# A change to a kernel

A Trainium2 kernel in Tile. Each change is traced through the code before it is run; then its result is given, and at the end why.

## The inputs

From the reference program:

~~~python
kernel_name = 'mk_adj_resnorm_d4_adj_512_0ef04c'
~~~

The reference program's inputs, by name, type and shape:

~~~text
x: float32 [128, 64, 512]
adj: float32 [128, 64, 64]
nodemask: bool [128, 64]
L0_gnn_W1: float32 [1024, 512]
L0_gnn_b1: float32 [1024]
L0_gnn_gamma: float32 [1024]
L0_gnn_beta: float32 [1024]
L0_gnn_W2: float32 [512, 1024]
L0_gnn_b2: float32 [512]
L1_gnn_w: float32 [512, 512]
L1_gnn_a: float32 [512]
L2_gnn_W1: float32 [512, 512]
L2_gnn_b1: float32 [512]
L2_gnn_W2: float32 [512, 512]
L2_gnn_b2: float32 [512]
L2_gnn_W3: float32 [512, 512]
L2_gnn_b3: float32 [512]
L3_gnn_W_qkv: float32 [512, 1536]
L3_gnn_W_out: float32 [512, 512]
L3_gnn_b_out: float32 [512]
~~~

## The kernel

This version passes the check below. Parts that the changes do not touch are left out, as marked.

~~~python
from contextlib import ExitStack, nullcontext
import concourse.bass as bass
import concourse.tile as tile
from concourse import mybir
from concourse.masks import make_identity
from concourse._compat import with_exitstack
FP = mybir.dt.float32
U8 = mybir.dt.uint8
AF = mybir.ActivationFunctionType
ALU = mybir.AluOpType
AX = mybir.AxisListType
P = 128
C = 64
D = 512
DH = 1024
HEADS = 8
G = 4
T = G * P
KD = D // P
Q = 256
EPS = 1e-5
BIG = 3.4028234663852886e38
LA = LD = LG = 0.33
B11, B21, B22, T1, T2, T3, T4 = range(7)
ORDER = (B11, T1, T2, B21, T3, B22, T4)
RING = 20
# ... lines 27 to 55 left out
):
    nc = tc.nc
    NT = x.shape[0]
    NPAIR = NT // P
    NGRP = NPAIR // G
    SCALE = 64 ** -0.5
    const = ctx.enter_context(tc.tile_pool(name="const", bufs=1))
    wring = ctx.enter_context(tc.tile_pool(name="wring", bufs=RING))
    xp = ctx.enter_context(tc.tile_pool(name="xp", bufs=3))
    big = ctx.enter_context(tc.tile_pool(name="big", bufs=8))
    sp = ctx.enter_context(tc.tile_pool(name="sp", bufs=3))
    work = ctx.enter_context(tc.tile_pool(name="work", bufs=7))
    grp = ctx.enter_context(tc.tile_pool(name="grp", bufs=2))
    small = ctx.enter_context(tc.tile_pool(name="small", bufs=4))
    dram = ctx.enter_context(tc.tile_pool(name="dram", bufs=1, space=bass.MemoryType.DRAM))
    ps_acc = ctx.enter_context(tc.tile_pool(name="ps_acc", bufs=4, space=bass.MemoryType.PSUM))
    ps_gt = ctx.enter_context(tc.tile_pool(name="ps_gt", bufs=4, space=bass.MemoryType.PSUM))
    ident = const.tile([P, P], FP, name="ident")
    make_identity(nc, ident)
    identc = const.tile([P, C], FP, name="identc")
    nc.vector.tensor_add(identc, ident[:, 0:C], ident[:, C:P])
    bones = const.tile([P, 2, C], FP, name="bones")
# ... lines 78 to 80 left out
    ones = const.tile([P, P], FP, name="ones")
    nc.vector.memset(ones, 1.0)
    eps_t = const.tile([P, 1], FP, name="eps_t")
    nc.vector.memset(eps_t, EPS)
    def load_group(q):
        g0 = q * 2 * G
        atc = grp.tile([P, G, C], FP, name=f"atc_{q}", tag="atc", bufs=3)
        nc.sync.dma_start(out=atc, in_=adjT[g0 : g0 + 2 * G].rearrange("(p g) e i -> (g e) p i", g=2))
        adn = grp.tile([P, G, C], FP, name=f"adn_{q}", tag="adn", bufs=2)
        nc.sync.dma_start(out=adn, in_=adj[g0 : g0 + 2 * G].rearrange("(p g) i e -> (g i) p e", g=2))
        wb = grp.tile([P, G, C], FP, name=f"wb_{q}", tag="wb", bufs=1)
        for h in range(2):
            nc.sync.dma_start(
                out=wb[h * C : (h + 1) * C],
                in_=adj[g0 : g0 + 2 * G, 0, :].rearrange("(p g) e -> g p e", g=2)[h].partition_broadcast(C),
            )
        xg = xp.tile([P, G, D], FP, name=f"x_{q}", tag="x")
        nc.sync.dma_start(
            out=xg, in_=x[q * T : (q + 1) * T, :].rearrange("(p t) d -> t p d", t=P)
        )
        atx = grp.tile([P, 2, C], FP, name=f"atx_{q}", tag="atx", bufs=3)
        for h in range(2):
            nc.sync.dma_start(
                out=atx[h * C : (h + 1) * C],
                in_=adjT[g0 : g0 + 2 * G].rearrange("(a z) e i -> z e a i", z=4)[1 + h],
            )
        return dict(q=q, atc=atc, atx=atx, adn=adn, wb=wb, x=xg)
    first = load_group(0)
    def load_row(src, n, name):
        t = const.tile([P, n], FP, name=name)
        nc.gpsimd.dma_start(out=t, in_=src.partition_broadcast(P))
        return t
    def load_col(src, n, name):
        t = const.tile([P, n], FP, name=name)
        nc.gpsimd.dma_start(out=t, in_=src.rearrange("(c p) -> p c", p=P))
        return t
    b1_bc = load_row(b1, DH, "b1_bc")
    ga_col = load_col(gamma, DH // P, "ga_col")
    be_col = load_col(beta, DH // P, "be_col")
# ... lines 120 to 124 left out
    wa_bc = const.tile([P, D], FP, name="wa_bc")
    bw_bc = const.tile([P, D], FP, name="bw_bc")
    mcol8 = const.tile([P, NPAIR], U8, name="mcol8")
    nc.gpsimd.dma_start(out=mcol8, in_=mask_col)
    mcol = const.tile([P, NPAIR], FP, name="mcol")
    nc.vector.tensor_copy(mcol, mcol8)
    mi8 = const.tile([P, NPAIR], U8, name="mi8")
    nc.gpsimd.dma_start(out=mi8, in_=mask_i)
    mi = const.tile([P, NPAIR], FP, name="mi")
    nc.vector.tensor_copy(mi, mi8)
    class Weight:
        def __init__(self, src, col0, name, halves=1, scaled=False):
            self.src, self.col0, self.name, self.halves, self.scaled = src, col0, name, halves, scaled
            self.kept = []
        def quad_src(self, u, k, n):
            r0, c0 = (u * 2 + k) * 2 * P, self.col0 + n * Q
            return self.src[r0 : r0 + 2 * P, c0 : c0 + Q].rearrange("(c p) n -> p c n", p=P)
        def tile(self, what, q, u):
            return wring.tile([P, 2, Q], FP, name=f"{self.name}{what}_{q}_{u}", tag="wq")
        def load(self, q, what, u):
            t = self.tile(f"w{what}", q, u)
            if what < 3 and not self.scaled:
                k, n = ((0, 0), (1, 0), (1, 1))[what]
                nc.sync.dma_start(out=t, in_=self.quad_src(u, k, n))
            else:
                nc.sync.dma_start(out=t, in_=self.kept[u][what])
            return t
        def load_quads(self):
            quads = []
            for u in range(self.halves):
                b = {}
                for k, n in ((0, 0), (0, 1), (1, 1), (1, 0)):
                    b[k, n] = self.tile(f"b{k}{n}", 0, u)
                    nc.sync.dma_start(out=b[k, n], in_=self.quad_src(u, k, n))
                quads.append(b)
            return quads
        def make(self, quads):
            got = [[None] * self.halves for _ in range(7)]
            if self.scaled:
                beta_times(quads)
            for u, b in enumerate(quads):
                if self.scaled:
                    for (k, n), t in b.items():
                        c0 = (u * 2 + k) * 2
                        g2 = ga_col[:, c0 : c0 + 2].unsqueeze(2).to_broadcast([P, 2, Q])
                        nc.vector.tensor_mul(t, t, g2)
                t1, t2, t3, t4 = (self.tile(f"t{n}", 0, u) for n in range(1, 5))
                nc.vector.tensor_sub(t1, b[0, 1], b[0, 0])
                nc.vector.tensor_sub(t2, b[1, 1], t1)
                nc.vector.tensor_sub(t3, b[1, 1], b[0, 1])
                nc.vector.tensor_sub(t4, b[1, 0], t2)
                made = {T1: t1, T2: t2, T3: t3, T4: t4}
                whole = {B11: b[0, 0], B21: b[1, 0], B22: b[1, 1]}
                kept = {}
                for what, t in (whole | made if self.scaled else made).items():
                    kept[what] = dram.tile([P, 2, Q], FP, name=f"{self.name}k{what}_{u}", tag=f"{self.name}k{what}_{u}")
                    nc.sync.dma_start(out=kept[what], in_=t)
                self.kept.append(kept)
                for what, t in (whole | made).items():
                    got[what][u] = t
            return got
    def beta_times(quads):
        bb = sp.tile([P, DH // P, P], FP, name="bb", tag="s")
        nc.vector.tensor_copy(bb, be_col.unsqueeze(2).to_broadcast([P, DH // P, P]))
        ps = ps_gt.tile([P, 2, Q], FP, name="bwps", tag="gt")
        for n in range(2):
            for c in range(DH // P):
                u, k, kc = c // 4, c // 2 % 2, c % 2
                nc.tensor.matmul(
                    ps[:, n, :], bb[:, c, :], quads[u][k, n][:, kc, :],
                    start=(c == 0 and n == 0), stop=(c == DH // P - 1), skip_group_check=True,
                )
        nc.scalar.copy(bw_bc, ps.rearrange("p n f -> p (n f)"))
    w_1 = [Weight(W1T, n * D, f"w1{'ab'[n]}") for n in range(2)]
    w_2 = Weight(W2T, 0, "w2", halves=2, scaled=True)
    w_g = [Weight(t, 0, f"gw{'abc'[n]}") for n, t in enumerate((gW1, gW2, gW3))]
    w_q, w_k, w_v = (Weight(Wqkv, n * D, f"w{'qkv'[n]}") for n in range(3))
    w_o = Weight(Wout, 0, "wo")
    class Stream:
        def __init__(self, uses):
            self.todo = []
            for wt, q in uses:
                if wt is None:
                    self.todo.append((wt, q, None, KD))
                elif q == 0:
                    self.todo.append((wt, q, None, 8 * wt.halves))
                else:
                    self.todo += [(wt, q, what, wt.halves) for what in ORDER]
            self.here = {}
            self.held = 0
        def pump(self):
            while self.todo and self.held + self.todo[0][3] <= RING:
                wt, q, what, n = self.todo.pop(0)
                if wt is None:
                    got = []
                    for c in range(KD):
                        t = wring.tile([P, D], FP, name=f"ww_{q}_{c}", tag="wq")
                        nc.sync.dma_start(out=t, in_=w[c * P : (c + 1) * P, :])
                        got.append(t)
                elif q == 0:
                    got = wt.load_quads()
                else:
                    got = [wt.load(q, what, u) for u in range(wt.halves)]
                self.here[wt, q, what] = got
                self.held += n
        def take(self, wt, q, what=None):
            self.pump()
            if wt is None:
                return self.here.pop((wt, q, None))
            if q > 0:
                return self.here.pop((wt, q, what))
            if (wt, q, None) in self.here:
                self.here[wt, q] = wt.make(self.here.pop((wt, q, None)))
            return self.here[wt, q][what]
        def done(self, wt, q, what=None):
            if wt is None:
                self.held -= KD
            elif q > 0:
                self.held -= wt.halves
            elif what == ORDER[-1]:
                self.held -= 8 * wt.halves
            self.pump()
    def make_wa():
        a_bc = work.tile([P, D], FP, name="a_bc", tag="w")
        nc.gpsimd.dma_start(out=a_bc, in_=a.partition_broadcast(P))
        wa_col = small.tile([P, KD], FP, name="wa_col", tag="wa_col", bufs=1)
        for c in range(KD):
            wr = work.tile([P, D], FP, name=f"wr_{c}", tag="w")
            nc.sync.dma_start(out=wr, in_=w[c * P : (c + 1) * P, :])
            prod = work.tile([P, D], FP, name=f"waprod_{c}", tag="w")
            nc.vector.tensor_mul(prod, wr, a_bc)
            nc.vector.reduce_sum(wa_col[:, c : c + 1], prod, axis=AX.X)
        dg = work.tile([P, KD, P], FP, name="wa_diag", tag="w")
        for c in range(KD):
            nc.vector.tensor_scalar_mul(dg[:, c, :], ident, wa_col[:, c : c + 1])
        ps = ps_gt.tile([P, D], FP, name="wa_ps", tag="gt")
        nc.tensor.matmul(ps, ones, dg.rearrange("p c d -> p (c d)"), start=True, stop=True)
        nc.scalar.copy(wa_bc, ps)
    def bcast(t, n):
        return t.unsqueeze(2).to_broadcast([P, n, C])
    def row2(t, c0):
        return t[:, c0 : c0 + Q].unsqueeze(1).to_broadcast([P, 2, Q])
    def rstd(mv, n, key):
        rs = small.tile([P, n], FP, name=f"rs_{key}", tag="rs")
        nc.scalar.activation(rs, mv[:, :, 1], AF.Sqrt, bias=eps_t)
        nc.vector.reciprocal(rs, rs)
        return rs
    def layer_norm(xg, key):
        mv = small.tile([P, G, 2], FP, name=f"mv_{key}", tag="mv")
        for p in range(G):
            st = small.tile([P, 6], FP, name=f"st_{key}_{p}", tag="st")
            nc.vector.bn_stats(st, xg[:, p, :])
            nc.vector.bn_aggr(mv[:, p, :], st)
        rs = rstd(mv, G, key)
        for p in range(G):
            nc.vector.tensor_scalar(
                xg[:, p, :], xg[:, p, :], mv[:, p, 0:1], rs[:, p : p + 1], ALU.subtract, ALU.mult
            )
    def graph_T(src, mat, dst, duo, key):
        ps = [ps_gt.tile([P, 4, 2, C], FP, name=f"gt_{key}_{duo}_{g}", tag="gt") for g in range(2)]
        for c in range(4):
            for p in range(2):
                for f in range(2):
                    for g in range(2):
                        rows, c0 = slice(g * C, (g + 1) * C), c * P + f * C
                        nc.tensor.matmul(
                            ps[g][f * C : (f + 1) * C, c, p, :],
                            src(2 * duo + p)[rows, c0 : c0 + C],
                            mat[rows, 2 * duo + p, :],
                            start=True, stop=True,
                        )
        o = dst[:, :, duo * Q : (duo + 1) * Q].rearrange("p c (a g i) -> p c a g i", a=2, g=2)
        for g in range(2):
            nc.scalar.copy(o[:, :, :, g, :], ps[g])
    last_add = {}
    def behind(key):
        return tc.issue_after(last_add[key]) if key in last_add else nullcontext()
    class Left:
        def __init__(self, key):
            self.key = key
            self.t = big.tile([P, KD, T], FP, name=f"aT_{key}", tag="big")
        def quad(self, m, k):
            return self.t[:, 2 * k : 2 * k + 2, m * Q : (m + 1) * Q]
        def sums(self):
            s = sp.tile([P, 3, 2, Q], FP, name=f"s_{self.key}", tag="s")
            s1, s2, s4 = (s[:, n] for n in range(3))
            s3 = self.quad(1, 0)
            nc.vector.tensor_add(s1, s3, self.quad(1, 1))
            nc.vector.tensor_sub(s2, s1, self.quad(0, 0))
            nc.vector.tensor_sub(s3, self.quad(0, 0), s3)
            nc.vector.tensor_sub(s4, self.quad(0, 1), s2)
            self.left = {
                B11: self.quad(0, 0), B21: self.quad(0, 1), B22: s4, T4: self.quad(1, 1),
                T1: s1, T2: s2, T3: s3,
            }
            return self
    def product(acc, lefts, wt_q, what, first, last, flipped):
        ws = stream.take(*wt_q, what)
        n_k = 2 * len(lefts)
        for blk in range(2):
            for i in range(n_k):
                left, wt = lefts[i // 2].left[what][:, i % 2], ws[i // 2][:, i % 2]
                if flipped:
                    lhsT, rhs = wt[:, blk * P : (blk + 1) * P], left
                else:
                    lhsT, rhs = left[:, blk * P : (blk + 1) * P], wt
                nc.tensor.matmul(
                    acc[:, blk, :], lhsT, rhs,
                    start=(first and blk == 0 and i == 0), stop=(last and i == n_k - 1),
                    skip_group_check=True,
                )
        stream.done(*wt_q, what)
    def multiply(lefts, wt_q, dst, key, flipped=False, res=None, before=None):
        acc = [ps_acc.tile([P, 2, Q], FP, name=f"{n}_{key}", tag="acc") for n in "ab"]
        def snap(ps, m, n, what):
            t = work.tile([P, 2, Q], FP, name=f"{what}_{key}", tag="w")
            if res is None:
                nc.scalar.copy(t, ps)
            else:
                nc.vector.tensor_add(t, ps, res(m, n))
            return t
        pa, pc = acc
        product(pa, lefts, wt_q, B11, True, False, flipped)
        if before is not None:
            before()
        s1 = snap(pa, 0, 0, "u1")
        product(pc, lefts, wt_q, T1, True, False, flipped)
        s5 = snap(pc, 1, 1, "u5")
        product(pa, lefts, wt_q, T2, False, False, flipped)
        s2 = snap(pa, 0, 1, "u2")
        yield
        pb = ps_acc.tile([P, 2, Q], FP, name=f"c_{key}", tag="acc")
        product(pb, lefts, wt_q, B21, True, True, flipped)
        nc.vector.tensor_add(dst(0, 0), pb, s1)
        product(pa, lefts, wt_q, T3, False, False, flipped)
        nc.vector.tensor_add(dst(1, 1), pa, s5)
        product(pc, lefts, wt_q, B22, False, True, flipped)
        last_add[key] = nc.vector.tensor_add(dst(0, 1), pc, s2).ins
        product(pa, lefts, wt_q, T4, False, True, flipped)
        if res is None:
            nc.scalar.copy(dst(1, 0), pa)
        else:
            nc.vector.tensor_add(dst(1, 0), pa, res(1, 0))
    def whole(gen):
        for _ in gen:
            pass
    def nat(t):
        return lambda m, n: t[:, 2 * m : 2 * m + 2, n * Q : (n + 1) * Q]
    def turned(t):
        return lambda m, n: t[:, 2 * n : 2 * n + 2, m * Q : (m + 1) * Q]
    def prepare(g):
        q, atc, adn, wb = g["q"], g["atc"], g["adn"], g["wb"]
        ht = grp.tile([P, G, C], FP, name=f"ht_{q}", tag="ht", bufs=1)
        nc.vector.tensor_scalar(ht, atc, 0.0, None, ALU.not_equal)
        hn = grp.tile([P, 2, G, C], FP, name=f"hn_{q}", tag="hn", bufs=1)
        nc.vector.tensor_scalar(hn[:, 0], adn, 0.0, None, ALU.not_equal)
        nc.vector.tensor_mul(hn[:, 1], hn[:, 0], wb)
        deg = small.tile([P, G], FP, name=f"deg_{q}", tag="deg")
        nc.vector.reduce_sum(deg, hn[:, 0], axis=AX.X)
        db = small.tile([P, 2, G], FP, name=f"db_{q}", tag="db")
        nc.vector.reduce_sum(db[:, 0], hn[:, 1], axis=AX.X)
        nc.vector.reduce_sum(db[:, 1], ht, axis=AX.X)
        rowsum = small.tile([P, G], FP, name=f"rowsum_{q}", tag="rowsum")
        nc.vector.reduce_sum(rowsum, adn, axis=AX.X)
        gt0 = small.tile([P, 2, G], FP, name=f"gt0_{q}", tag="gt0")
        nc.vector.tensor_scalar(gt0, db, 0.0, None, ALU.is_gt)
        inv = small.tile([P, 2, G], FP, name=f"inv_{q}", tag="inv")
        nc.vector.tensor_mul(inv, db, gt0)
        nc.vector.tensor_sub(inv, inv, gt0)
        nc.vector.tensor_scalar_add(inv, inv, 1.0)
        nc.vector.reciprocal(inv, inv)
        nc.vector.tensor_mul(inv, inv, gt0)
        cs = small.tile([P, G], FP, name=f"cs_{q}", tag="cs")
        nc.vector.tensor_mul(cs, inv[:, 0], deg)
        g["cs"], g["rowsum"] = cs, rowsum
        dg = grp.tile([P, G, C], FP, name=f"dg_{q}", tag="dg", bufs=1)
        nc.vector.tensor_mul(dg, identc.unsqueeze(1).to_broadcast([P, G, C]), bcast(inv[:, 0], G))
        hb = grp.tile([P, G, C], FP, name=f"hb_{q}", tag="hb", bufs=1)
        nc.vector.tensor_mul(hb, ht, bcast(inv[:, 1], G))
        rb_ps = ps_gt.tile([P, G, C], FP, name=f"rbps_{q}", tag="gt")
        nc.tensor.matmul(
            rb_ps.rearrange("p a t -> p (a t)"), bones.rearrange("p g j -> p (g j)"),
            dg.rearrange("p a t -> p (a t)"), start=True, stop=True,
        )
        rb = grp.tile([P, G, C], FP, name=f"rb_{q}", tag="rb", bufs=1)
        nc.scalar.copy(rb, rb_ps)
        sm = grp.tile([P, G, C], FP, name=f"smat_{q}", tag="smat", bufs=2)
        s_ps = [ps_gt.tile([P, G, C], FP, name=f"sps_{q}_{h}", tag="gt") for h in range(2)]
        for p in range(G):
            for h in range(2):
                rows = slice(h * C, (h + 1) * C)
                nc.tensor.matmul(s_ps[h][rows, p, :], ht[rows, p, :], hb[rows, p, :], start=True, stop=True)
        for h in range(2):
            rows = slice(h * C, (h + 1) * C)
            nc.vector.tensor_mul(sm[rows], s_ps[h][rows], rb[rows])
        g["sm"] = sm
    def prepare_masks(g):
        q = g["q"]
        mj = grp.tile([P, 2, 2, C], U8, name=f"mj_{q}", tag="mj", bufs=1)
# ... lines 424 to 428 left out
        mr = grp.tile([P, G, C], U8, name=f"mr_{q}", tag="mr", bufs=1)
# ... lines 430 to 434 left out
        neg = grp.tile([P, 2, 2, C], FP, name=f"neg_{q}", tag="neg", bufs=1)
# ... lines 436 to 440 left out
        m2 = grp.tile([P, G, C], FP, name=f"m2_{q}", tag="m2", bufs=1)
        nc.vector.tensor_mul(m2, mr, bcast(mcol[:, q * G : (q + 1) * G], G))
        adt = grp.tile([P, G, C], FP, name=f"adt_{q}", tag="adt", bufs=1)
# ... lines 444 to 446 left out
        nc.vector.scalar_tensor_tensor(adt, g["atc"], LG / LA, adt, ALU.mult, ALU.add)
        nc.vector.tensor_mul(adt, adt, m2)
        g["neg"], g["adt"] = neg, adt
    def first_half(g):
        q, xg = g["q"], g["x"]
# ... lines 452 to 457 left out
        h = [big.tile([P, 2, DH], FP, name=f"h_{q}_{m}", tag="big") for m in range(2)]
        for n in range(2):
            for _ in multiply(
                [left], (w_1[n], q),
                lambda m, k: h[m][:, :, n * D + k * Q : n * D + (k + 1) * Q],
                f"l0w1{n}_{q}",
                res=lambda m, k: row2(b1_bc, n * D + k * Q),
            ):
                yield "w1" + "ab"[n] + "1"
            yield "w1" + "ab"[n]
            if n == 0:
                st = small.tile([P, G, 2, 6], FP, name=f"sth_{q}", tag="sth", bufs=2)
            with behind(f"l0w1{n}_{q}"):
                for m in range(2):
                    hn = h[m][:, :, n * D : (n + 1) * D]
# ... lines 473 to 475 left out
            if n == 0:
                with behind(f"l0w10_{q}"):
                    for p in range(G):
                        nc.vector.scalar_tensor_tensor(xg[:, p, :], xg[:, p, :], 2.0, b2_bc, ALU.mult, ALU.add)
                    if q > 0:
                        constant(g)
                yield "resid"
        for m in range(2):
            mv = small.tile([P, 2, 2], FP, name=f"mvh_{q}_{m}", tag="mvh")
            for p in range(2):
                nc.vector.bn_aggr(mv[:, p, :], st[:, 2 * m + p].rearrange("p c s -> p (c s)"))
            rs = rstd(mv, 2, f"h_{q}_{m}")
            for p in range(2):
                nc.vector.tensor_scalar(
                    h[m][:, p, :], h[m][:, p, :], mv[:, p, 0:1], rs[:, p : p + 1], ALU.subtract, ALU.mult
                )
        yield "lnh"
        lefts = [Left(f"l0h{u}_{q}") for u in range(2)]
        for duo in range(2):
            for u in range(2):
                graph_T(
                    lambda p: h[p // 2][:, p % 2, u * D : (u + 1) * D], g["sm"], lefts[u].t, duo, f"l0h{u}_{q}"
                )
            if duo == 0:
                yield "c2a"
        for left in lefts:
            left.sums()
        yield "c2b"
        gen = multiply(lefts, (w_2, q), nat(xg), f"l0w2_{q}", res=nat(xg), before=(lambda: constant(g)) if q == 0 else None)
        next(gen)
        yield "w21"
        whole(gen)
        layer_norm(xg, f"l0_{q}")
        if q == 0:
            make_wa()
        s4 = small.tile([P, G], FP, name=f"s4_{q}", tag="s4")
        for p in range(G):
            prod = work.tile([P, D], FP, name=f"xwa_{q}_{p}", tag="w")
            nc.vector.scalar_tensor_tensor(
                prod, xg[:, p, :], 1.0, wa_bc, ALU.mult, ALU.mult, accum_out=s4[:, p : p + 1]
            )
        e = grp.tile([P, G, C], FP, name=f"e_{q}", tag="e", bufs=1)
        nc.vector.tensor_mul(e, identc.unsqueeze(1).to_broadcast([P, G, C]), bcast(s4, G))
        yield "w2"
        ss = ps_gt.tile([P, G, C], FP, name=f"ss_{q}", tag="gt")
        nc.tensor.matmul(
            ss.rearrange("p a i -> p (a i)"), bones.rearrange("p g j -> p (g j)"),
            e.rearrange("p a i -> p (a i)"), start=True, stop=True,
        )
        t = grp.tile([P, G, C], FP, name=f"t_{q}", tag="t", bufs=1)
        nc.vector.tensor_add(t, ss, bcast(s4, G))
        nc.scalar.activation(t, t, AF.Tanh, scale=0.125)
        nc.vector.scalar_tensor_tensor(t, t, 0.1, t, ALU.mult, ALU.max)
        nc.scalar.activation(t, t, AF.Exp, scale=8.0)
        tn = grp.tile([P, G, C], FP, name=f"tn_{q}", tag="tn", bufs=1)
        nc.vector.tensor_mul(tn, t, g["adn"])
        nc.vector.tensor_mul(t, t, g["atc"])
        r = small.tile([P, G], FP, name=f"r_{q}", tag="r")
# ... lines 534 to 542 left out
        for p in range(G):
            ps = ps_acc.tile([P, D], FP, name=f"l1w_{q}_{p}", tag="acc")
# ... lines 545 to 553 left out
        yield "p2"
    def constant(g):
        for p in range(G):
            nc.vector.scalar_tensor_tensor(
                g["x"][:, p, :], bw_bc, g["cs"][:, p : p + 1], g["x"][:, p, :], ALU.mult, ALU.add
            )
    def second_half(g):
        q, xg = g["q"], g["x"]
# ... lines 562 to 568 left out
        for _ in multiply([left], (w_g[0], q), turned(h1.t), f"l2a_{q}", flipped=True):
# ... lines 570 to 574 left out
        g2 = big.tile([P, G, D], FP, name=f"g2_{q}", tag="big")
        for _ in multiply([h1], (w_g[1], q), nat(g2), f"l2b_{q}"):
# ... lines 577 to 583 left out
        for c2 in range(2):
            ps = [ps_gt.tile([P, 2, G, C], FP, name=f"gth2_{q}_{c2}_{h}", tag="gt") for h in range(2)]
# ... lines 586 to 604 left out
        g3 = big.tile([P, G, D], FP, name=f"g3_{q}", tag="big")
        for _ in multiply([h2], (w_g[2], q), nat(g3), f"l2c_{q}"):
            yield "l2c1"
        yield "l2c"
        for duo in range(2):
            ps = [ps_gt.tile([P, D], FP, name=f"agg_{q}_{duo}_{p}", tag="gt") for p in range(2)]
# ... lines 611 to 624 left out
        for duo in range(2):
            ps = [ps_gt.tile([P, KD, 2, C], FP, name=f"xtp_{q}_{duo}_{h}", tag="gt") for h in range(2)]
# ... lines 627 to 639 left out
        qT = big.tile([P, KD, T], FP, name=f"qT_{q}", tag="big")
        for _ in multiply([left], (w_q, q), turned(qT), f"q_{q}", flipped=True):
            yield "q1"
        yield "q"
        kT = big.tile([P, KD, T], FP, name=f"kT_{q}", tag="big")
        for _ in multiply([left], (w_k, q), turned(kT), f"k_{q}", flipped=True):
# ... lines 646 to 649 left out
        v = big.tile([P, G, D], FP, name=f"v_{q}", tag="big")
        for _ in multiply([left], (w_v, q), nat(v), f"v_{q}"):
            yield "v1"
        yield "v"
        softmax(g, 0, probs[0], (0, 1))
        with behind(f"v_{q}"):
            softmax(g, 1, probs[1], (0,))
        yield "soft"
        with behind(f"l0w10_{q + 2}"):
            softmax(g, 1, probs[1], (1,))
        yield "soft2"
        left = Left(f"oT_{q}")
        for duo in range(2):
            attend(g, duo, probs[duo], v, left)
        yield "pv"
        left.sums()
        yield "osum"
        for _ in multiply([left], (w_o, q), nat(xg), f"wo_{q}", res=nat(xg)):
            yield "o1"
        layer_norm(xg, f"l3_{q}")
        nc.sync.dma_start(
            out=out[q * T : (q + 1) * T, :].rearrange("(p t) d -> t p d", t=P), in_=xg
        )
        yield "o"
    def scores(g, duo, qT, kT):
        q = g["q"]
        ps = [ps_gt.tile([P, 512], FP, name=f"dot_{q}_{duo}_{h2}", tag="gt") for h2 in range(2)]
        for hc in range(4):
            for gg in range(2):
                for p in range(2):
                    t0, c0 = (2 * duo + p) * P + gg * C, (2 * hc + gg) * C
                    for h2 in range(2):
                        rows = slice(h2 * C, (h2 + 1) * C)
                        nc.tensor.matmul(
                            ps[h2][p * C : (p + 1) * C, c0 : c0 + C],
                            qT[rows, hc, t0 : t0 + C],
                            kT[rows, hc, t0 : t0 + C],
                            start=True,
                            stop=True,
                        )
        ds = []
        for h2 in range(2):
            key = f"{q}_{duo}_{h2}"
            d = work.tile([P, 8, C], FP, name=f"sm_{key}", tag="w")
            nc.vector.scalar_tensor_tensor(
                d.rearrange("p (c g) j -> p c (g j)", g=2),
                ps[h2].rearrange("p (c t) -> p c t", c=4),
                SCALE,
                g["neg"][:, duo].rearrange("p g j -> p (g j)").unsqueeze(1).to_broadcast([P, 4, P]),
                ALU.mult,
                ALU.add,
            )
            ds.append(d)
        return ds
    def softmax(g, duo, ds, h2s):
        for h2 in h2s:
            d, key = ds[h2], f"{g['q']}_{duo}_{h2}"
            mx = small.tile([P, 8], FP, name=f"mx_{key}", tag="mx")
            nc.vector.reduce_max(mx, d, axis=AX.X)
            nc.vector.tensor_sub(d, d, bcast(mx, 8))
            nc.scalar.activation(d, d, AF.Exp)
            sm = small.tile([P, 8], FP, name=f"sum_{key}", tag="sum")
            nc.vector.reduce_sum(sm, d, axis=AX.X)
            nc.vector.reciprocal(sm, sm)
            nc.vector.tensor_mul(d, d, bcast(sm, 8))
    def attend(g, duo, probs, v, left):
        q = g["q"]
        ps = [ps_gt.tile([P, HEADS, C], FP, name=f"ptp_{q}_{duo}_{p}", tag="gt") for p in range(2)]
# ... lines 718 to 726 left out
        for p in range(2):
            pt = work.tile([P, HEADS, C], FP, name=f"pt_{q}_{duo}_{p}", tag="w")
# ... lines 729 to 732 left out
        ps = [ps_acc.tile([P, 4, 2, C], FP, name=f"pv_{q}_{duo}_{gg}", tag="acc") for gg in range(2)]
        for hc in range(4):
            for p in range(2):
                for h2 in range(2):
                    hd = 2 * hc + h2
                    for gg in range(2):
                        rows = slice(gg * C, (gg + 1) * C)
                        nc.tensor.matmul(
                            ps[gg][h2 * C : (h2 + 1) * C, hc, p, :],
                            v[rows, 2 * duo + p, hd * C : (hd + 1) * C],
                            pts[p][rows, h2 * 4 + hc, :],
                            start=True,
                            stop=True,
                        )
        o4 = left.t[:, :, duo * Q : (duo + 1) * Q].rearrange("p c (a g i) -> p c a g i", a=2, g=2)
        for gg in range(2):
            nc.scalar.mul(o4[:, :, :, gg, :], ps[gg], LA)
    order = """
        t.v1 a.c1 t.v b.gt t.soft a.w1a1 a.w1a t.soft2 a.resid b.l2a1 b.l2a a.w1b1 a.w1b t.pv a.lnh t.osum
        b.l2b1 a.c2a b.l2b a.c2b b.gb3 load a.w21 b.gh a.w2 b.l2c1 b.l2c a.ss t.o1 a.c3 b.agg t.o a.p1 b.xT
        a.p2 b.q1 b.q b.k1 prep b.k b.dots
    """.split()
    steps = range(NGRP + 2)
    used = {
        "a.w1a": w_1[0], "a.w1b": w_1[1], "a.w2": w_2, "a.p2": None, "b.l2a": w_g[0], "b.l2b": w_g[1],
        "b.l2c": w_g[2], "b.q": w_q, "b.k": w_k, "t.v": w_v, "t.o": w_o,
    }
    lag = {"a": 0, "b": 1, "t": 2}
    stream = Stream([
        (used[what], step - lag[what[0]])
        for step in steps for what in order
        if what in used and 0 <= step - lag[what[0]] < NGRP
    ])
    groups = {0: first}
    prepare(first)
    gens = {}
    for step in steps:
        if step < NGRP:
            gens["a", step] = first_half(groups[step])
            gens["b", step] = second_half(groups[step])
        for what in order:
            if what in ("load", "prep"):
                if step + 1 < NGRP:
                    if what == "load":
                        groups[step + 1] = load_group(step + 1)
                    else:
                        prepare(groups[step + 1])
                continue
            who, name = what.split(".")
            q = step - lag[who]
            if 0 <= q < NGRP:
                did = next(gens["a" if who == "a" else "b", q])
                assert did == name, (did, name)
        groups.pop(step - 2, None)
def kernel(
    x, adj, nodemask, L0_gnn_W1, L0_gnn_b1, L0_gnn_gamma, L0_gnn_beta, L0_gnn_W2, L0_gnn_b2,
    L1_gnn_w, L1_gnn_a, L2_gnn_W1, L2_gnn_b1, L2_gnn_W2, L2_gnn_b2, L2_gnn_W3, L2_gnn_b3,
    L3_gnn_W_qkv, L3_gnn_W_out, L3_gnn_b_out,
):
    import numpy as np
    import concourse.bacc as bacc
    from concourse.bass_utils import run_bass_kernel_spmd
    N, C_, D_ = np.shape(x)
    n_pair = N // 2
    mask = np.ascontiguousarray(nodemask).view(np.uint8)
    duos = mask.reshape(n_pair // 2, 2, 2, C)
    wqkv = np.asarray(L3_gnn_W_qkv).reshape(D, HEADS, 3, D // HEADS).transpose(0, 2, 1, 3)
    ins = dict(
        x=np.asarray(x).reshape(N * C, D),
        adj=adj,
        adjT=np.asarray(adj).transpose(0, 2, 1),
        mask_j=duos.transpose(1, 0, 2, 3).reshape(2, n_pair * C),
        mask_i=duos.transpose(1, 3, 0, 2).reshape(P, n_pair),
        mask_grp=mask.reshape(n_pair, 2, C).transpose(1, 0, 2).reshape(2, n_pair * C),
        mask_col=mask.reshape(n_pair, P).T,
        W1T=np.asarray(L0_gnn_W1).T,
        b1=L0_gnn_b1,
        gamma=L0_gnn_gamma,
        beta=L0_gnn_beta,
        W2T=np.asarray(L0_gnn_W2).T,
        b2=L0_gnn_b2,
        w=L1_gnn_w,
        a=L1_gnn_a,
        gW1=L2_gnn_W1,
        gb1=L2_gnn_b1,
        gW2=L2_gnn_W2,
        gb2=L2_gnn_b2,
        gW3=L2_gnn_W3,
        gb3=L2_gnn_b3,
        Wqkv=wqkv.reshape(D, 3 * D),
        Wout=L3_gnn_W_out,
        bout=L3_gnn_b_out,
    )
    nc = bacc.Bacc("TRN2", target_bir_lowering=False, num_devices=1)
    arrays, args = {}, {}
    for name, v in ins.items():
        v = np.ascontiguousarray(v)
        arrays[f"in_{name}_dram"] = v
        args[name] = nc.dram_tensor(
            f"in_{name}_dram", v.shape, mybir.dt.from_np(v.dtype), kind="ExternalInput"
        ).ap()
    args["out"] = nc.dram_tensor("out_0_dram", (N * C, D), FP, kind="ExternalOutput").ap()
    with tile.TileContext(nc) as tc:
        kernel_body(tc, **args)
    r = run_bass_kernel_spmd(nc, [arrays], core_ids=[0])
    return r.results[0]["out_0_dram"].reshape(N, C, D)
~~~

## The check

Each version is built for the chip and then run in the instruction-level simulator with its race detector on. The run must end, and the outputs must be finite and agree with the reference within bounds. A version can fail by a data race, a semaphore race, a deadlock, NaN or inf, wrong values, a read of memory that it has not written, or a refusal by the build. The simulator fills memory that was never written with NaN and refuses most reads of bytes that still belong to an earlier tile. Tile gives a tile its slot at its first write; tiles of one tag take their slots in the order in which the code first writes them, while other ready work may be reordered; a deadlock over slots is found when the kernel is built.

## Change 1, to the kernel above

~~~diff
--- before.py
+++ after.py
@@ -85,15 +85,15 @@
     def load_group(q):
         g0 = q * 2 * G
         atc = grp.tile([P, G, C], FP, name=f"atc_{q}", tag="atc", bufs=3)
-        nc.sync.dma_start(out=atc, in_=adjT[g0 : g0 + 2 * G].rearrange("(p g) e i -> (g e) p i", g=2))
-        adn = grp.tile([P, G, C], FP, name=f"adn_{q}", tag="adn", bufs=2)
-        nc.sync.dma_start(out=adn, in_=adj[g0 : g0 + 2 * G].rearrange("(p g) i e -> (g i) p e", g=2))
         wb = grp.tile([P, G, C], FP, name=f"wb_{q}", tag="wb", bufs=1)
         for h in range(2):
             nc.sync.dma_start(
                 out=wb[h * C : (h + 1) * C],
                 in_=adj[g0 : g0 + 2 * G, 0, :].rearrange("(p g) e -> g p e", g=2)[h].partition_broadcast(C),
             )
+        adn = grp.tile([P, G, C], FP, name=f"adn_{q}", tag="adn", bufs=2)
+        nc.sync.dma_start(out=adn, in_=adj[g0 : g0 + 2 * G].rearrange("(p g) i e -> (g i) p e", g=2))
+        nc.sync.dma_start(out=atc, in_=adjT[g0 : g0 + 2 * G].rearrange("(p g) e i -> (g e) p i", g=2))
         xg = xp.tile([P, G, D], FP, name=f"x_{q}", tag="x")
         nc.sync.dma_start(
             out=xg, in_=x[q * T : (q + 1) * T, :].rearrange("(p t) d -> t p d", t=P)
@@ -158,43 +158,56 @@
                     nc.sync.dma_start(out=b[k, n], in_=self.quad_src(u, k, n))
                 quads.append(b)
             return quads
-        def make(self, quads):
-            got = [[None] * self.halves for _ in range(7)]
-            if self.scaled:
-                beta_times(quads)
-            for u, b in enumerate(quads):
-                if self.scaled:
-                    for (k, n), t in b.items():
-                        c0 = (u * 2 + k) * 2
-                        g2 = ga_col[:, c0 : c0 + 2].unsqueeze(2).to_broadcast([P, 2, Q])
-                        nc.vector.tensor_mul(t, t, g2)
-                t1, t2, t3, t4 = (self.tile(f"t{n}", 0, u) for n in range(1, 5))
-                nc.vector.tensor_sub(t1, b[0, 1], b[0, 0])
-                nc.vector.tensor_sub(t2, b[1, 1], t1)
-                nc.vector.tensor_sub(t3, b[1, 1], b[0, 1])
-                nc.vector.tensor_sub(t4, b[1, 0], t2)
-                made = {T1: t1, T2: t2, T3: t3, T4: t4}
-                whole = {B11: b[0, 0], B21: b[1, 0], B22: b[1, 1]}
-                kept = {}
-                for what, t in (whole | made if self.scaled else made).items():
-                    kept[what] = dram.tile([P, 2, Q], FP, name=f"{self.name}k{what}_{u}", tag=f"{self.name}k{what}_{u}")
-                    nc.sync.dma_start(out=kept[what], in_=t)
-                self.kept.append(kept)
-                for what, t in (whole | made).items():
-                    got[what][u] = t
-            return got
-    def beta_times(quads):
-        bb = sp.tile([P, DH // P, P], FP, name="bb", tag="s")
-        nc.vector.tensor_copy(bb, be_col.unsqueeze(2).to_broadcast([P, DH // P, P]))
-        ps = ps_gt.tile([P, 2, Q], FP, name="bwps", tag="gt")
-        for n in range(2):
-            for c in range(DH // P):
-                u, k, kc = c // 4, c // 2 % 2, c % 2
-                nc.tensor.matmul(
-                    ps[:, n, :], bb[:, c, :], quads[u][k, n][:, kc, :],
-                    start=(c == 0 and n == 0), stop=(c == DH // P - 1), skip_group_check=True,
-                )
-        nc.scalar.copy(bw_bc, ps.rearrange("p n f -> p (n f)"))
+        def keep(self, u, tiles, queue):
+            kept = {}
+            for what, t in tiles.items():
+                kept[what] = dram.tile([P, 2, Q], FP, name=f"{self.name}k{what}_{u}", tag=f"{self.name}k{what}_{u}")
+                queue.dma_start(out=kept[what], in_=t)
+            self.kept.append(kept)
+        def make(self, quads, engine):
+            (b,) = quads
+            t1, t2, t3, t4 = (self.tile(f"t{n}", 0, 0) for n in range(1, 5))
+            engine.tensor_sub(t1, b[0, 1], b[0, 0])
+            engine.tensor_sub(t2, b[1, 1], t1)
+            engine.tensor_sub(t3, b[1, 1], b[0, 1])
+            engine.tensor_sub(t4, b[1, 0], t2)
+            made = {T1: t1, T2: t2, T3: t3, T4: t4}
+            self.keep(0, made, nc.sync)
+            return {what: [t] for what, t in ({B11: b[0, 0], B21: b[1, 0], B22: b[1, 1]} | made).items()}
+        def make_scaled(self):
+            self.raw = []
+            for u in range(2):
+                b = big.tile([P, 4, 2, Q], FP, name=f"{self.name}b_{u}", tag="big")
+                for n, (k, m) in enumerate(((0, 0), (0, 1), (1, 1), (1, 0))):
+                    nc.sync.dma_start(out=b[:, n], in_=self.quad_src(u, k, m))
+                self.raw.append(b)
+            for u in range(2):
+                s = big.tile([P, 4, 2, Q], FP, name=f"{self.name}s_{u}", tag="big")
+                t = big.tile([P, 4, 2, Q], FP, name=f"{self.name}t_{u}", tag="big")
+                for n, k in enumerate((0, 0, 1, 1)):
+                    for c in range(2):
+                        f = (u * 2 + k) * 2 + c
+                        nc.scalar.mul(s[:, n, c], self.raw[u][:, n, c], ga_col[:, f : f + 1])
+                nc.gpsimd.tensor_sub(t[:, 0], s[:, 1], s[:, 0])
+                nc.gpsimd.tensor_sub(t[:, 1], s[:, 2], t[:, 0])
+                nc.gpsimd.tensor_sub(t[:, 2], s[:, 2], s[:, 1])
+                nc.gpsimd.tensor_sub(t[:, 3], s[:, 3], t[:, 1])
+                self.keep(u, {
+                    B11: s[:, 0], B21: s[:, 3], B22: s[:, 2],
+                    T1: t[:, 0], T2: t[:, 1], T3: t[:, 2], T4: t[:, 3],
+                }, nc.gpsimd)
+        def beta_times(self):
+            bb = sp.tile([P, DH // P, P], FP, name="bb", tag="s")
+            nc.vector.tensor_copy(bb, be_col.unsqueeze(2).to_broadcast([P, DH // P, P]))
+            ps = ps_gt.tile([P, 2, Q], FP, name="bwps", tag="gt")
+            for n in range(2):
+                for c in range(DH // P):
+                    u, k, kc = c // 4, c // 2 % 2, c % 2
+                    nc.tensor.matmul(
+                        ps[:, n, :], bb[:, c, :], self.raw[u][:, ((0, 1), (3, 2))[k][n], kc, :],
+                        start=(c == 0 and n == 0), stop=(c == DH // P - 1), skip_group_check=True,
+                    )
+            nc.scalar.copy(bw_bc, ps.rearrange("p n f -> p (n f)"))
     w_1 = [Weight(W1T, n * D, f"w1{'ab'[n]}") for n in range(2)]
     w_2 = Weight(W2T, 0, "w2", halves=2, scaled=True)
     w_g = [Weight(t, 0, f"gw{'abc'[n]}") for n, t in enumerate((gW1, gW2, gW3))]
@@ -206,22 +219,25 @@
             for wt, q in uses:
                 if wt is None:
                     self.todo.append((wt, q, None, KD))
-                elif q == 0:
-                    self.todo.append((wt, q, None, 8 * wt.halves))
+                elif q == 0 and not wt.scaled:
+                    self.todo.append((wt, q, None, 8))
                 else:
                     self.todo += [(wt, q, what, wt.halves) for what in ORDER]
             self.here = {}
             self.held = 0
         def pump(self):
             while self.todo and self.held + self.todo[0][3] <= RING:
-                wt, q, what, n = self.todo.pop(0)
+                wt, q, what, n = self.todo[0]
+                if wt is not None and what is not None and len(wt.kept) < wt.halves:
+                    break
+                self.todo.pop(0)
                 if wt is None:
                     got = []
                     for c in range(KD):
                         t = wring.tile([P, D], FP, name=f"ww_{q}_{c}", tag="wq")
                         nc.sync.dma_start(out=t, in_=w[c * P : (c + 1) * P, :])
                         got.append(t)
-                elif q == 0:
+                elif what is None:
                     got = wt.load_quads()
                 else:
                     got = [wt.load(q, what, u) for u in range(wt.halves)]
@@ -231,18 +247,20 @@
             self.pump()
             if wt is None:
                 return self.here.pop((wt, q, None))
-            if q > 0:
+            if q > 0 or wt.scaled:
                 return self.here.pop((wt, q, what))
             if (wt, q, None) in self.here:
-                self.here[wt, q] = wt.make(self.here.pop((wt, q, None)))
+                self.here[wt, q] = wt.make(
+                    self.here.pop((wt, q, None)), nc.gpsimd if wt is w_1[1] else nc.vector
+                )
             return self.here[wt, q][what]
         def done(self, wt, q, what=None):
             if wt is None:
                 self.held -= KD
-            elif q > 0:
+            elif q > 0 or wt.scaled:
                 self.held -= wt.halves
             elif what == ORDER[-1]:
-                self.held -= 8 * wt.halves
+                self.held -= 8
             self.pump()
     def make_wa():
         a_bc = work.tile([P, D], FP, name="a_bc", tag="w")
@@ -264,19 +282,20 @@
         return t.unsqueeze(2).to_broadcast([P, n, C])
     def row2(t, c0):
         return t[:, c0 : c0 + Q].unsqueeze(1).to_broadcast([P, 2, Q])
-    def rstd(mv, n, key):
+    def rstd(mv, n, key, part=None):
         rs = small.tile([P, n], FP, name=f"rs_{key}", tag="rs")
-        nc.scalar.activation(rs, mv[:, :, 1], AF.Sqrt, bias=eps_t)
-        nc.vector.reciprocal(rs, rs)
+        at = slice(0, n) if part is None else slice(part[0], part[-1] + 1)
+        nc.scalar.activation(rs[:, at], mv[:, at, 1], AF.Sqrt, bias=eps_t)
+        nc.vector.reciprocal(rs[:, at], rs[:, at])
         return rs
-    def layer_norm(xg, key):
+    def layer_norm(xg, key, pairs=range(G)):
         mv = small.tile([P, G, 2], FP, name=f"mv_{key}", tag="mv")
-        for p in range(G):
+        for p in pairs:
             st = small.tile([P, 6], FP, name=f"st_{key}_{p}", tag="st")
             nc.vector.bn_stats(st, xg[:, p, :])
             nc.vector.bn_aggr(mv[:, p, :], st)
-        rs = rstd(mv, G, key)
-        for p in range(G):
+        rs = rstd(mv, G, key, pairs)
+        for p in pairs:
             nc.vector.tensor_scalar(
                 xg[:, p, :], xg[:, p, :], mv[:, p, 0:1], rs[:, p : p + 1], ALU.subtract, ALU.mult
             )
@@ -334,7 +353,7 @@
                     skip_group_check=True,
                 )
         stream.done(*wt_q, what)
-    def multiply(lefts, wt_q, dst, key, flipped=False, res=None, before=None):
+    def multiply(lefts, wt_q, dst, key, flipped=False, res=None):
         acc = [ps_acc.tile([P, 2, Q], FP, name=f"{n}_{key}", tag="acc") for n in "ab"]
         def snap(ps, m, n, what):
             t = work.tile([P, 2, Q], FP, name=f"{what}_{key}", tag="w")
@@ -345,8 +364,6 @@
             return t
         pa, pc = acc
         product(pa, lefts, wt_q, B11, True, False, flipped)
-        if before is not None:
-            before()
         s1 = snap(pa, 0, 0, "u1")
         product(pc, lefts, wt_q, T1, True, False, flipped)
         s5 = snap(pc, 1, 1, "u5")
@@ -477,9 +494,10 @@
                 with behind(f"l0w10_{q}"):
                     for p in range(G):
                         nc.vector.scalar_tensor_tensor(xg[:, p, :], xg[:, p, :], 2.0, b2_bc, ALU.mult, ALU.add)
-                    if q > 0:
-                        constant(g)
                 yield "resid"
+        with behind(f"l0w10_{q}"):
+            constant(g)
+        yield "const"
         for m in range(2):
             mv = small.tile([P, 2, 2], FP, name=f"mvh_{q}_{m}", tag="mvh")
             for p in range(2):
@@ -501,13 +519,11 @@
         for left in lefts:
             left.sums()
         yield "c2b"
-        gen = multiply(lefts, (w_2, q), nat(xg), f"l0w2_{q}", res=nat(xg), before=(lambda: constant(g)) if q == 0 else None)
+        gen = multiply(lefts, (w_2, q), nat(xg), f"l0w2_{q}", res=nat(xg))
         next(gen)
         yield "w21"
         whole(gen)
         layer_norm(xg, f"l0_{q}")
-        if q == 0:
-            make_wa()
         s4 = small.tile([P, G], FP, name=f"s4_{q}", tag="s4")
         for p in range(G):
             prod = work.tile([P, D], FP, name=f"xwa_{q}_{p}", tag="w")
@@ -666,10 +682,15 @@
         yield "osum"
         for _ in multiply([left], (w_o, q), nat(xg), f"wo_{q}", res=nat(xg)):
             yield "o1"
-        layer_norm(xg, f"l3_{q}")
-        nc.sync.dma_start(
-            out=out[q * T : (q + 1) * T, :].rearrange("(p t) d -> t p d", t=P), in_=xg
-        )
+        o = out[q * T : (q + 1) * T, :].rearrange("(p t) d -> t p d", t=P)
+        if q < NGRP - 1:
+            layer_norm(xg, f"l3_{q}")
+            nc.sync.dma_start(out=o, in_=xg)
+        else:
+            for m in range(2):
+                pairs = range(2 * m, 2 * m + 2)
+                layer_norm(xg, f"l3_{q}_{m}", pairs)
+                nc.sync.dma_start(out=o[:, pairs[0] : pairs[-1] + 1], in_=xg[:, pairs[0] : pairs[-1] + 1])
         yield "o"
     def scores(g, duo, qT, kT):
         q = g["q"]
@@ -747,43 +768,57 @@
         o4 = left.t[:, :, duo * Q : (duo + 1) * Q].rearrange("p c (a g i) -> p c a g i", a=2, g=2)
         for gg in range(2):
             nc.scalar.mul(o4[:, :, :, gg, :], ps[gg], LA)
+    start = """
+        a0.c1 a0.w1a1 w2 a0.w1a a0.resid a0.w1b1 load1 a0.w1b a0.const0 bw wa prep1 a1.c1 a1.w1a1 a1.w1a
+        a0.c2a a0.c2b a0.w21 a0.w2 a1.resid a1.w1b1 a1.w1b a1.const a1.lnh a0.ss a0.c3 a0.p1 a0.p2
+        a1.c2a a1.c2b load2 a1.w21 b0.gt a1.w2 b0.l2a1 b0.l2a a1.ss b0.l2b1 a1.c3 b0.l2b b0.gb3 b0.gh a1.p1
+        a1.p2 b0.l2c1 b0.l2c b0.agg prep2 a2.c1 a2.w1a1 a2.w1a a2.resid b0.xT b0.q1 b0.q b0.k1 b0.k b0.dots
+    """.replace("a0.const0", "a0.const a0.lnh").split()
     order = """
-        t.v1 a.c1 t.v b.gt t.soft a.w1a1 a.w1a t.soft2 a.resid b.l2a1 b.l2a a.w1b1 a.w1b t.pv a.lnh t.osum
-        b.l2b1 a.c2a b.l2b a.c2b b.gb3 load a.w21 b.gh a.w2 b.l2c1 b.l2c a.ss t.o1 a.c3 b.agg t.o a.p1 b.xT
-        a.p2 b.q1 b.q b.k1 prep b.k b.dots
+        t.v1 a.c1 t.v b.gt t.soft a.w1a1 a.w1a t.soft2 a.resid b.l2a1 b.l2a a.w1b1 a.w1b t.pv a.const a.lnh
+        t.osum b.l2b1 a.c2a b.l2b a.c2b b.gb3 load a.w21 b.gh a.w2 b.l2c1 b.l2c a.ss t.o1 a.c3 b.agg t.o a.p1
+        b.xT a.p2 b.q1 b.q b.k1 prep b.k b.dots
     """.split()
-    steps = range(NGRP + 2)
+    lag = {"a": 0, "b": 1, "t": 2}
+    todo = []
+    for what in start:
+        who, dot, name = what.partition(".")
+        if dot:
+            todo.append((who[0], int(who[1:]), name))
+        else:
+            todo.append((what.rstrip("12") if what != "w2" else what, int(what[-1]) if what[-1] in "12" else 0, None))
+    for step in range(2, NGRP + 2):
+        for what in order:
+            who, dot, name = what.partition(".")
+            q = step - lag[who] if dot else step + 1
+            if 0 <= q < NGRP and (who, q, name) not in todo:
+                todo.append((who, q, name or None))
     used = {
-        "a.w1a": w_1[0], "a.w1b": w_1[1], "a.w2": w_2, "a.p2": None, "b.l2a": w_g[0], "b.l2b": w_g[1],
-        "b.l2c": w_g[2], "b.q": w_q, "b.k": w_k, "t.v": w_v, "t.o": w_o,
+        ("a", "w1a"): w_1[0], ("a", "w1b"): w_1[1], ("a", "w2"): w_2, ("a", "p2"): None, ("b", "l2a"): w_g[0],
+        ("b", "l2b"): w_g[1], ("b", "l2c"): w_g[2], ("b", "q"): w_q, ("b", "k"): w_k, ("b", "v"): w_v,
+        ("b", "o"): w_o,
     }
-    lag = {"a": 0, "b": 1, "t": 2}
-    stream = Stream([
-        (used[what], step - lag[what[0]])
-        for step in steps for what in order
-        if what in used and 0 <= step - lag[what[0]] < NGRP
-    ])
+    todo = [("b" if who == "t" else who, q, name) for who, q, name in todo]
+    stream = Stream([(used[who, name], q) for who, q, name in todo if (who, name) in used])
     groups = {0: first}
     prepare(first)
     gens = {}
-    for step in steps:
-        if step < NGRP:
-            gens["a", step] = first_half(groups[step])
-            gens["b", step] = second_half(groups[step])
-        for what in order:
-            if what in ("load", "prep"):
-                if step + 1 < NGRP:
-                    if what == "load":
-                        groups[step + 1] = load_group(step + 1)
-                    else:
-                        prepare(groups[step + 1])
-                continue
-            who, name = what.split(".")
-            q = step - lag[who]
-            if 0 <= q < NGRP:
-                did = next(gens["a" if who == "a" else "b", q])
-                assert did == name, (did, name)
-        groups.pop(step - 2, None)
+    for who, q, name in todo:
+        if who == "load":
+            groups[q] = load_group(q)
+        elif who == "prep":
+            prepare(groups[q])
+        elif who == "w2":
+            w_2.make_scaled()
+        elif who == "bw":
+            w_2.beta_times()
+        elif who == "wa":
+            make_wa()
+        else:
+            if (who, q) not in gens:
+                gens[who, q] = (first_half if who == "a" else second_half)(groups[q])
+            did = next(gens[who, q])
+            assert did == name, (did, name)
 def kernel(
     x, adj, nodemask, L0_gnn_W1, L0_gnn_b1, L0_gnn_gamma, L0_gnn_beta, L0_gnn_W2, L0_gnn_b2,
     L1_gnn_w, L1_gnn_a, L2_gnn_W1, L2_gnn_b1, L2_gnn_W2, L2_gnn_b2, L2_gnn_W3, L2_gnn_b3,
~~~

### Trace

1. Hunks in order.
- load_group: DMA order becomes wb, adn, atc. Tags and bufs are unchanged.
- Weight: `make` is now single-half with an engine argument. `keep` takes a queue. `make_scaled` adds six "big" tiles [P,4,2,Q] (b, s, t per half). `beta_times` reads `self.raw` through "s" and "gt".
- Stream: w_2 always streams from `kept`; pump breaks until `kept` is full; w_1[1] is made on gpsimd.
- rstd and layer_norm take a subset of pairs.
- multiply loses `before`.
- first_half: `constant(g)` moves to a new stage "const"; `make_wa` is removed.
- Last group: norm and store in two halves.
- Schedule: `start` list, new `order`, flat `todo`.

2. Parsing `start`. The replace turns `a0.const0` into `a0.const a0.lnh`. "w2" gives ("w2",2,None), "load1" gives ("load",1), "bw" gives ("bw",0), "wa" gives ("wa",0). The head of the list is therefore: a0.c1, a0.w1a1, w2, a0.w1a, a0.resid, a0.w1b1, load1, a0.w1b, a0.const, a0.lnh, bw, wa, prep1.

Do the names meet the yields? first_half yields w1a1, w1a, resid, w1b1, w1b, const, lnh, c2a, c2b, w21, w2, and then hidden stages. The old order gives c1 first and ss, c3, p1, p2 last. Groups a0, a1 and a2 follow that sequence. The b0 stages run gt, l2a1, l2a, l2b1, l2b, gb3, gh, l2c1, l2c, agg, xT, q1, q, k1, k, dots, as in the old order. In step 2, a2's c1, w1a1, w1a and resid are already in `todo` and are skipped. `load` in step 2 gives q=3, and t in step 2 gives q=0. The assert holds on these.

3. Who writes `bw_bc` before its first read? The only printed writer is `nc.scalar.copy(bw_bc, ps.rearrange(...))` in `beta_times`. The reader is `constant`: `scalar_tensor_tensor(g["x"][:, p, :], bw_bc, g["cs"][:, p : p + 1], g["x"][:, p, :], ALU.mult, ALU.add)`.

In the old code for q=0, `product(pa, ..., B11)` called `take`, which called `make` and then `beta_times`. Only after that did `before()` run `constant`. That hook is the removed ordering.

In the new code, which `next` traces `constant(g)`? After `yield "w1b"`, the next `next` runs the n=1 `behind` block, skips `if n == 0`, leaves the loop, runs `constant(g)` and yields "const". So the read is traced at entry a0.const. `bw` comes two entries later, after a0.lnh.

`bw_bc = const.tile([P, D], FP, name="bw_bc")` has no writer at that point in program order. Lines 120 to 124 precede its creation. The other left-out parts cannot be checked, and the verdict rests on the printed writer. The four VectorE reads at a0.const (p=0..3) therefore have no producer. The later ScalarE copy is a write after those reads, so it is ordered behind them. The `behind("l0w10_0")` edge orders the reads only after a w1a add. Group 0 reads `bw_bc` unwritten on every schedule, and the values go into `xg`, which w2 uses through `res=nat(xg)`.

4. What does that read meet? Tile gives a tile its slot at its first write, and none has been traced. The `const` pool has bufs=1 and one name per tile, so the bytes have no earlier tile. The cause is a read of unwritten memory. If the read is let through, NaN times `cs` enters x of group 0 and reaches the output. A builder check on a tile read before any write is also possible. The Trainium skill does not say which report comes first.

5. Could a slot deadlock in "big" (8 slots) stop the build earlier? The hidden c1 stage creates `left` before the printed code uses `[left]`.
- First writes of group 0 in code order: left0 (c1), raw0, raw1, s0, t0, s1, t1 (w2), h0[0], h0[1] (w1a, through `dst`). That is nine tiles. The snaps of w1a1 go to "w", so h is not yet written there.
- s and t are released once the gpsimd subs and the `keep` DMAs finish. These need only the raw loads and `ga_col`, so h0[1] obtains a slot.
- raw0 and raw1 are held until bw, and left0 until w1b ends.
- After bw: h0 (2), left1, h1 (2) make 5. a0.c2a adds two lefts, 7 in all. h0 frees at c2b. a1.w1b frees left1.
- Later: at a2.w1a, left2 and h2 (2) are held, 3 slots, through b0.xT to b0.dots. Those stages add left, qT and kT, giving 6. t.v adds v, giving 7, less whatever dots has freed. b1.gt adds a left and b1.l2a adds h1. qT and kT die at dots, and b0's left dies at v. The count stays near 7, with hidden tiles uncounted.
No cycle follows from the printed lines.

6. Tag "s" (3 slots). `bb` is 8·128·4 = 4 KiB, under the 6 KiB of `sums`. At bw, s of left0 is free, since w1b is done. Late in `start`, s of left2 is held from a2.c1 until a2.w1b in step 2, alongside the s of b0's q/k/v left and one for b1.gt. That makes three, and v frees one before l2a ends. This is tight but fits. Each new big tile is 4·2·256·4 = 8 KiB, equal to [P,KD,T], so there is no growth.

7. Stream against RING=20. The uses are w1a0 (8), w1b0 (8), w1a1, w2_0, w1b1, p2_0, and so on. The first pump holds 16. It then reaches (w1a,1,B11) with `kept` empty and breaks. `make` fills `kept`, and later pumps take up to four singles. w1a group 1 is consumed before w2 group 0, which matches `todo`. `w_2.kept` has length 2 from entry w2. `done` subtracts 8 at T4 for q=0 unscaled, KD for a `wt` of None, and `halves` otherwise, matching the additions. w_g[0] group 0 needs 8, reached once p2_0 and the first product of w2_1 are done; p2_1 comes later in the uses, after l2b0. Each `take` finds its key.

8. Index checks in `make_scaled`. The slots are n=0 (0,0), 1 (0,1), 2 (1,1), 3 (1,0), with k = (0,0,1,1) matching. t0 = b01−b00, t1 = b11−t0, t2 = b11−b01, t3 = b10−t1, as before. B21 = s[:,3] and B22 = s[:,2] are correct. In `beta_times`, `((0, 1), (3, 2))[k][n]` maps (1,0) to 3 and (1,1) to 2, which is correct, and it reads the unscaled raw tiles. `f` runs 0..7 within `ga_col`'s 8 columns. The gpsimd operands are all SBUF, and each sub reads the same partitions it writes. `keep` writes the DRAM tiles at w2, before any `load` reads them.

9. `wa` precedes a0.w2, where `wa_bc` is first read, so that move is sound. `cs` of group 1 comes from prep1, before a1.const. Groups 1 and above read `bw_bc` after bw.

10. Split layer norm for the last group. m=0 has `at = slice(0, 2)` and m=1 has `slice(2, 4)`. `mv` and `rs` are written and read only in those columns, and the stores cover pairs 0–1 and 2–3. The default `range(G)` gives `slice(0, 4)`. The call `rstd(mv, 2, ...)` has part None and gives `slice(0, 2)`. No unwritten column is touched.

11. Weighing. The one certain fault is in step 3: `constant` for group 0 reads `bw_bc` before `beta_times` writes it, on any schedule. The slot pressure in steps 5 and 6 is only a possibility through hidden tiles. The forecast is failure as a read of never-written memory. NaN in group 0 is the next likely label, and a build refusal comes after that.

Verdict before the run: it reads memory that it has not written, or goes out of bounds (chance of passing: 3 in 100).

### Result

The version read memory that it had not written, or went out of bounds.

~~~text
RuntimeError: Attempt to read data for sbuf tensor bw_bc_131 (id: 25) accessed memory that's uninitialized
~~~

## Trying a fix

Step 3 found it: `bw_bc_131` in the message is the tile `bw_bc`, read by `constant` at `a0.const` while `bw` stands two entries later in `start`. The repair must place `bw` before `a0.const0`; other groups already read it later.

~~~diff
--- before.py
+++ after.py
@@ -770,5 +770,5 @@
             nc.scalar.mul(o4[:, :, :, gg, :], ps[gg], LA)
     start = """
-        a0.c1 a0.w1a1 w2 a0.w1a a0.resid a0.w1b1 load1 a0.w1b a0.const0 bw wa prep1 a1.c1 a1.w1a1 a1.w1a
+        a0.c1 a0.w1a1 w2 a0.w1a a0.resid a0.w1b1 load1 a0.w1b bw a0.const0 wa prep1 a1.c1 a1.w1a1 a1.w1a
         a0.c2a a0.c2b a0.w21 a0.w2 a1.resid a1.w1b1 a1.w1b a1.const a1.lnh a0.ss a0.c3 a0.p1 a0.p2
         a1.c2a a1.c2b load2 a1.w21 b0.gt a1.w2 b0.l2a1 b0.l2a a1.ss b0.l2b1 a1.c3 b0.l2b b0.gb3 b0.gh a1.p1
~~~

`w2` has loaded both raw halves by then, so `beta_times` can write `bw_bc` after `a0.w1b`, and the four reads of `constant` then depend on that copy. Its `bb` takes one of three slots of tag "s", where the sums of the first left are done, and the use order of the ring stays. The remaining risk is a second fault in the new schedule, such as slot pressure in "big" or a hidden stage. Chance of passing: 86 in 100.

The patched version passed the check.

The run confirms that the patched schedule builds and passes the check; it was not run on a chip. The patch cures the fault: `bw` is traced before `a0.const`, and the reads then depend on the copy. Every part of the change stays; what it gives up is `a0.const` and `a0.lnh` being traced ahead of `bw`.

## Why change 1 failed

The rule comes from the code and the message: a read depends on the writes traced before it, so a tile's producer has to be traced before its first reader. A later write is only ordered behind the read and gives it no data.

In the original kernel, `take` called `make` and so `beta_times` during the B11 product, and `before()` ran `constant` after it. The change removed that hook.

The code settles the chip case: group 0 would add stale SBUF bytes times `cs` in place of the beta term, giving wrong output (not run).

The trace in hindsight. Step 3 decided it, by the right cause. The message settles step 4's doubt: the uninitialized-read error came first, ahead of NaN or a build refusal. The failing version was built, so the slot doubts of steps 5 and 6 did not stop it, and the patched version's pass closes them for its own schedule, along with the `take` and assert checks of steps 2 and 7. Those counts rested on left-out lines (c1, gt, xT, dots), as did step 3's claim that nothing writes `bw_bc` before a0.const, which the message confirms. What steps 8 to 10 judge is the same in the patched version, and its pass bears out their verdict of soundness. The trace named no second fault, and none showed.

To carry over. When a one-time constant's producer is moved out of a lazy call into a schedule list, expand the list and confirm that the entry that writes the tile comes before the first stage that reads it, for group 0 especially.
